# A change to a kernel

A Trainium2 kernel in raw Bass. Each change is traced through the code before it is run; then its result is given, and at the end why.

## The inputs

From the reference program:

~~~python
kernel_name = 'mk_sandwich_d1_jaxref_r8_6a6fe5'
~~~

The reference program's inputs, by name, type and shape:

~~~text
L0_attn_x: float32 [4, 512, 128]
L0_attn_w_qkv: float32 [384, 128]
L0_attn_w_out: float32 [128, 128]
L0_ffn_router_w: float32 [128, 8]
L0_ffn_w1: float32 [8, 128, 128]
L0_ffn_w2: float32 [8, 128, 128]
L0_ffn_shared_gate_up: float32 [128, 256]
L0_ffn_shared_down: float32 [128, 128]
L0_ffn_shared_gate_w: float32 [128, 1]
~~~

## The kernel

This version passes the check below. Parts that the changes do not touch are left out, as marked.

~~~python
import math
from contextlib import ExitStack
import concourse.bass as bass
from concourse import mybir
F32 = mybir.dt.float32
F32R = mybir.dt.float32r
U32 = mybir.dt.uint32
ACT = mybir.ActivationFunctionType
ALU = mybir.AluOpType
AX = mybir.AxisListType
P = 128
B, T, D = 4, 512, 128
NT = T // P
HT = NT // 2
TH = T // 2
H, HD = 16, 8
G = 4
HG = H // G
KEYS = 64
KB = NT * KEYS
# ... lines 21 to 24 left out
VW = 32
QSCALE = float(HD) ** -0.5
EPS = 1e-5
ADDED = 4
TANH = 4
MROW = 96
C_ID = 0
# ... lines 32 to 39 stand in the diff
        return 1
    return 4 + n % 2 if n < E + 2 else (2, 4, 3)[(n - E - 2) % 3]
def output_bank(m, tile=0):
    if m == (E + 1) * B - 1 and tile >= HT:
        return 0
    return (3, 0)[m % 2] if m < E + 1 else 5 + (m - E - 1) % 3
def scalar_k(b, k):
# ... lines 47 to 55 left out
def program(nc, x, w_qkvT, w_outT, router_w, w1, w2, gate_up, down, gate_w, xp, consts, out):
    with ExitStack() as ctx:
# ... lines 58 to 61 left out
        cst = sb("cst", [P, C_END])
        sel = sb("sel", [P, G, 8, 32], F32R)
# ... lines 64 to 66 left out
        xTh = sb("xTh", [P, T], F32R)
        xTl = sb("xTl", [P, T], F32R)
# ... lines 69 to 72 left out
        qch = sb("qch", [P, T], F32R)
        qcl = sb("qcl", [P, T], F32R)
# ... lines 75 to 78 left out
        Qs = sb("Qs", [P, 2, G, T], F32R)
        Ks = sb("Ks", [P, G, KB], F32R)
        Kb = sb("Kb", [P, 2, G, NT, HG, KEYS], F32R)
        Vb = sb("Vb", [P, 2, NT, H // 2, VW])
        AVs = sb("AVs", [P, 2, 2 * P])
        kone = sb("kone", [P, G, HG, KEYS], F32R)
        negm = sb("negm", [P, 2, NT, H])
        Mq = sb("Mq", [P, 2, NT, P], F32R)
        Pr = sb("Pr", [P, 4, 4, P])
        rden = sb("rden", [P, 2, 2, H, 2])
        Y = sb("Y", [P, NT, D])
        O = sb("O", [P, 2, NT, D])
        oT = sb("oT", [P, T])
        TR = sb("TR", [P, B, NT, D])
        X3 = sb("X3", [P, NT, D])
        XH = sb("XH", [P, B, T], F32R)
        XL = sb("XL", [P, B, T], F32R)
        w1n = sb("w1n", [P, E, D])
        w1h = sb("w1h", [P, E, D], F32R)
# ... lines 98 to 106 left out
        hs0 = sb("hs0", [P, 4, T])
# ... lines 108 to 127 left out
        RS = sb("RS", [P, 4, B, NT])
        NM = sb("NM", [P, 4, B, NT])
        nhalf = sb("nhalf", [P, NT])
        warm = sb("warm", [P, 1])
        base = sb("base", [P, NT, E + 1])
        ps = [ctx.enter_context(nc.psum_tensor(f"bank{i}", [P, 512], F32)) for i in range(8)]
        S1, S2 = ps[0:2], ps[2:4]
# ... lines 135 to 141 stand in the diff
                 "nx dl ez sm pb m8 i8 eq cw sg "
                 "yc h th_s sh0 sh hp ys ya yb pa fa f1 f2 mh_s step").split()
        S = {n: sem(n) for n in names}
        ld_x = [sem(f"ld_x{b}") for b in range(B)]
        ld_xp = [sem(f"ld_xp{b}") for b in range(B)]
        st, ag, ve, pw, nm = ([sem(f"{n}{k}") for k in range(4)] for n in ("st", "ag", "ve", "pw", "nm"))
        stored = [sem(f"stored{b}") for b in range(B)]
        ld_x0 = [sem(f"ld_x0_{h}") for h in range(2)]
        kdma = [sem(f"kdma{u}") for u in range(2)]
        ident = cst[:, C_ID:C_ID + P]
# ... lines 152 to 154 left out
        def bank(t, n, w=P):
            return t[:, 0:n * w].rearrange("p (n w) -> p n w", n=n)
        def y_bank(b):
            return PA if b + 1 < B - 1 else S1[0]
        def x3_bank(b):
            return PA if b + 2 < B - 1 else S1[1]
# ... lines 161 to 170 left out
        def _(sp):
# ... lines 172 to 179 left out
            sp.dma_start(w1n[:], w1.rearrange("e d f -> d e f")).then_inc(S["ld_w1"], 16)
# ... lines 181 to 185 left out
            sp.wait_ge(S["kones"], 1)
            for u in range(2):
                for s in range(NT):
                    sp.dma_start(Kb[MROW:P, u, :, s].bitcast(F32), kone[MROW:P].bitcast(F32)).then_inc(kdma[u], 16)
            for b in range(B - 1):
                sp.wait_ge(S["f2"], NT * (b + 1))
                sp.dma_start(out_v[b], FO[:, b % 2]).then_inc(stored[b], 16)
            for h in range(2):
                sp.wait_ge(S["f2"], NT * (B - 1) + HT * (h + 1))
                sp.dma_start(out_v[B - 1][:, HT * h:HT * (h + 1)],
                             FO[:, (B - 1) % 2, HT * h:HT * (h + 1)]).then_inc(stored[B - 1], 16)
            for b in range(B):
# ... lines 198 to 209 stand in the diff
            def key_columns(b):
                if b >= 1:
                    pool.wait_ge(S["v_ps"], b)
                for to, src, done in ((xkh, xTh, "xh"), (xkl, xTl, "xl")):
                    pool.wait_ge(S[done], b + 2)
                    nc.gpsimd.tensor_copy(
                        to[:].rearrange("p s (two k) -> p s two k", two=2),
                        src[:, 0:T:2].rearrange("p (s k) -> p s k", s=NT).unsqueeze(2)
                        .to_broadcast([P, NT, 2, KEYS])).then_inc(S["xk"], 1)
            def router_exp(b):
                pool.wait_ge(S["base_set"], 2)
                pool.wait_ge(S["dl"], 2 * (b + 1))
                nc.gpsimd.tensor_tensor(EX[:, b], base[:], DL[:, b], ALU.pow).then_inc(S["ez"], 2)
            def powers_0(h):
                t0, t1 = HT * h, HT * (h + 1)
# ... lines 225 to 252 stand in the diff
            w_low(gul[:], gun[:], guh[:], S["guhs"], 1, S["guls"])
            def add_weighted(b):
                for j in (1, 2) if b < B - 1 else (1,):
                    pool.wait_ge(S["yb"], weighted((E + 1) * b + 2 * j + 2)[1])
                    if j == 2:
                        pool.wait_ge(S["pa"], 2 * b + 1)
                    nc.gpsimd.tensor_tensor(Tm[:, 0], Tm[:, 0], Tm[:, j], ALU.add).then_inc(S["pa"], 1)
            for i in range(B):
                if i >= 1:
                    powers(1, i - 1)
                if i + 2 < B:
                    key_columns(i + 2)
                if i == 0:
                    powers(0, 3)
                if i >= 1:
# ... lines 268 to 274 stand in the diff
                powers(3, b)
                if b == 0:
                    powers(1, B - 1)
                    powers(2, B - 1)
                if b == 1:
                    router_exp(B - 1)
                add_weighted(b + 1)
            for h in range(2):
                pool.wait_ge(ve[3], B + h)
                nc.gpsimd.tensor_tensor(RS[:, 3, B - 1, HT * h:HT * (h + 1)], VE[:, 3, B - 1, HT * h:HT * (h + 1)],
                                        nhalf[:, 0:HT], ALU.pow).then_inc(pw[3], 1)
# ... lines 286 to 294 stand in the diff
                return mm(out_, wh, vl, start=False, stop=True)
            def x_T_0(h):
                if h == 0:
                    pe.wait_ge(S["ld_cst"], 16)
                for t in range(HT):
                    pe.wait_ge(S["xn"], HT * h + t + 1)
                    i = tp((PA, PBk)[h][:, t * P:(t + 1) * P], XN[:, 0, HT * h + t], ident)
                i.then_inc(S["xT_ps"], 1)
            def qkv_0(h):
                pe.wait_ge(S["xh"], h + 1)
                pe.wait_ge(S["xl"], h + 1)
                if h == 0:
                    pe.wait_ge(S["wTh"], 1)
                    pe.wait_ge(S["wTl"], 1)
                t0, t1 = TH * h, TH * (h + 1)
                split3((PD, S2[1])[h][:, 0:KH], wqkvh[:, 1], wqkvl[:, 1],
                       xTh[:, t0:t1:2], xTl[:, t0:t1:2]).then_inc(S["kc"], 1)
                split3((PC, S2[0])[h][:, 0:TH], wqkvh[:, 0], wqkvl[:, 0],
                       xTh[:, t0:t1], xTl[:, t0:t1]).then_inc(S["qc"], 1)
            def select_k_0(h):
                if h == 0:
                    pe.wait_ge(S["selr"], 2)
                pe.wait_ge(S["kh"], h + 1)
                pe.wait_ge(S["kl"], h + 1)
                for g in range(G):
                    o = (PA, PBk)[h][0:MROW, g * KH:(g + 1) * KH]
                    mm(o, sel[:, g, 4:7], kch[:, KH * h:KH * (h + 1)], start=True, stop=False)
                    i = mm(o, sel[:, g, 5:8], kcl[:, KH * h:KH * (h + 1)], start=False, stop=True)
                i.then_inc(S["ks_ps"], 1)
            def select_q_0(h, pair):
                pe.wait_ge(S["qh"], h + 1)
                pe.wait_ge(S["ql"], h + 1)
                for j in range(2):
                    o = ((PC, PD), S2)[h][pair][0:MROW, j * TH:(j + 1) * TH]
                    mm(o, sel[:, 2 * pair + j, 0:3], qch[:, TH * h:TH * (h + 1)], start=True, stop=False)
                    i = mm(o, sel[:, 2 * pair + j, 2:5], qcl[:, TH * h:TH * (h + 1)], start=False, stop=True)
                i.then_inc(S["qs_ps"], 1)
            def x_T(b):
                pe.wait_ge(*((S["ks"], 1) if b == 1 else (S["qs_a"], 3 * b + 1)))
                if b >= 3:
                    pe.wait_ge(S["yc"], b - 2)
                for t in range(NT):
                    pe.wait_ge(S["xn"], NT * b + t + 1)
                    i = tp(PA[:, t * P:(t + 1) * P], XN[:, b % 2, t], ident)
                i.then_inc(S["xT_ps"], 1)
# ... lines 340 to 346 stand in the diff
                pe.wait_ge(S["kh"], b + 2)
                pe.wait_ge(S["kl"], b + 2)
                for half in range(2):
                    if half == 1:
                        pe.wait_ge(S["qh"], b + 2)
                        pe.wait_ge(S["ql"], b + 2)
                    for g in (0, 1):
                        o = (PA, PBk)[half][0:MROW, g * KB:(g + 1) * KB]
                        mm(o, sel[:, 2 * half + g, 4:7], kch[:], start=True, stop=False)
                        i = mm(o, sel[:, 2 * half + g, 5:8], kcl[:], start=False, stop=True)
                    i.then_inc(S["ks_ps"], 1)
            def select_q(b, g):
                if g < 2:
                    pe.wait_ge(S["ks"], 2 * b + g + 1)
                else:
                    pe.wait_ge(S["qs_a"], 3 * b + g)
                o = (PA, PBk)[g % 2][0:MROW, :]
# ... lines 364 to 373 stand in the diff
                i.then_inc(S["v_ps"], 1)
            def scores_q(b, s, halves=(0, 1)):
                for half in halves:
                    n = (b * NT + s) * 2 + half
                    if b == 0:
                        pe.wait_ge(S["qs_a"], 2 * (s // HT) + half + 1)
                        pe.wait_ge(S["kb_d"], HG * (s // HT + 1))
                    elif half == 0:
                        pe.wait_ge(S["qs_a"], 3 * b + 3)
                        pe.wait_ge(S["kb_d"], HG * (b + 2))
                    else:
                        pe.wait_ge(S["qs_a"], 3 * b + 4)
                        pe.wait_ge(S["qs_d"], b)
                    if n >= 2:
                        pe.wait_ge(S["mx"], n - 1)
                    for j in range(2):
                        g = 2 * half + j
                        i = mm(S1[n % 2][:, j * 256:(j + 1) * 256], Qs[0:MROW, b % 2, g, s * P:(s + 1) * P],
                               Kb[0:MROW, b % 2, g, s], start=True, stop=True)
                    i.then_inc(S["s1"], 1)
            def max_T(b):
                pe.wait_ge(S["mq"], 2 * (b + 1))
                if b >= 1:
                    pe.wait_ge(S["avc"], NT * b)
                for s in range(NT):
                    i = tp(PC[:, s * P:(s + 1) * P], Mq[:, b % 2, s].bitcast(F32), ident)
                i.then_inc(S["mT_ps"], 1)
            def scores_k(b, s, halves=(0, 1)):
                for half in halves:
                    n = (b * NT + s) * 2 + half
                    pe.wait_ge(*((S["mev_d"], b + 1) if half else (S["mev_a"], 2 * b + 2)))
                    if b < 2 and s == 0 and half == 0:
                        pe.wait_ge(kdma[b], 16 * NT)
                    if n >= 2:
                        pe.wait_ge(S["ex"], n if b == B - 1 else n - 1)
                    for j in range(4):
                        g, pr = 2 * half + j // 2, j % 2
                        i = mm(S2[s2_bank(n)][:, j * P:(j + 1) * P],
                               Kb[:, b % 2, g, s, 2 * pr:2 * pr + 2],
                               Qs[:, b % 2, g, s * P:(s + 1) * P], start=True, stop=True)
                    i.then_inc(S["s2"], 1)
            def attend(b, s):
                if s == 0:
                    pe.wait_ge(S["mev_a"], 2 * b + 2)
# ... lines 418 to 424 stand in the diff
                    for j in range(4):
                        i = mm(PC[j * VW:(j + 1) * VW, (s % 2) * 2 * P + half * P:(s % 2) * 2 * P + (half + 1) * P],
                               Vb[:, b % 2, s, half * 4 + j], Pr[:, n % 4, j], start=True, stop=True)
# ... lines 428 to 435 stand in the diff
                    c = (s % 2) * 2 * P + half * P
                    i = tp(PD[:, c:c + P], AVs[:, s % 2, half * P:(half + 1) * P], ident)
                i.then_inc(S["at"], 1)
            def output_T(b):
                pe.wait_ge(S["on"], 2 * (b + 1))
                for s in range(NT):
                    i = tp(PD[:, s * P:(s + 1) * P], O[:, b % 2, s], ident)
                i.then_inc(S["oT_ps"], 1)
            def project(b):
                pe.wait_ge(S["oTs"], b + 1)
                if b == 0:
                    pe.wait_ge(S["ld_wout"], 16)
                if b < B - 2:
                    pe.wait_ge(S["qs_a"], 3 * (b + 3) + 1)
# ... lines 450 to 453 left out
                for s in range(NT):
                    i = mm(y_bank(b)[:, s * P:(s + 1) * P], oT[:, s * P:(s + 1) * P], woT[:], start=True, stop=True)
                i.then_inc(S["y"], 1)
            def moe_in(b):
# ... lines 458 to 464 left out
                for s in range(NT):
                    i = tp(x3_bank(b)[:, s * P:(s + 1) * P], X3[:, s], ident)
                i.then_inc(S["x3T_ps"], 1)
            def router(b):
# ... lines 469 to 471 left out
                pe.wait_ge(S["rwls"], 1)
                for s in range(NT):
                    xh, xl = XH[:, b, s * P:(s + 1) * P], XL[:, b, s * P:(s + 1) * P]
                    o = x3_bank(b)[:, s * RC:(s + 1) * RC]
                    mm(o, xh, rwh[:], start=True, stop=False)
                    mm(o, xh, rwl[:], start=False, stop=False)
# ... lines 478 to 514 stand in the diff
                scores_k(i, 1)
                attend(i, 0)
                scores_q(i + 1, 1)
                if i >= 2:
                    moe_in(i - 2)
                values(i + 1)
                if p1:
                    x_T(i + 2)
                scores_k(i, 2)
# ... lines 524 to 530 left out
                scores_k(i, 3)
# ... lines 532 to 539 left out
            def hidden(n, wh, wl, b):
                if b == 0:
                    if n == 0:
                        pe.wait_ge(S["vb"], 2 * B)
                        pe.wait_ge(S["qs_a"], 3 * B + 1)
# ... lines 545 to 566 left out
            def outputs(n, lhs, w):
# ... lines 568 to 574 left out
                elif n < E + 4:
                    pe.wait_ge(*((S["sh"], made(0, E - 1)[1]), (S["avc"], NT * B), (S["oTs"], B))[n - E - 1])
# ... lines 577 to 580 left out
                for s in range(NT):
                    i = mm(ps[output_bank(n, s)][:, s * P:(s + 1) * P], lhs[:, s * P:(s + 1) * P], w,
# ... lines 583 to 590 left out
            def expert_h(b, e):
                hidden((E + 2) * b + 2 + e, w1h[:, e], w1l[:, e], b)
# ... lines 593 to 599 left out
            for n_ in ("w1hs", "w1ls", "guhs", "guls"):
# ... lines 601 to 603 left out
            max_T(i)
# ... lines 605 to 607 left out
            scores_k(i, 0, (0,))
            up(0)
            project(i - 1)
            scores_k(i, 0, (1,))
            expert_h(0, 0)
            scores_k(i, 1, (0,))
            shared_o(0)
            scores_k(i, 1, (1,))
# ... lines 616 to 618 left out
            scores_k(i, 2, (0,))
            expert_o(0, 0)
            scores_k(i, 2, (1,))
# ... lines 622 to 624 left out
            scores_k(i, 3, (0,))
            expert_o(0, 1)
            scores_k(i, 3, (1,))
# ... lines 628 to 665 left out
        def _(act):
            A = nc.scalar.activation
            act.dma_start(XP[:, 0, 0:HT], xp_v[0][:, 0:HT]).then_inc(ld_x0[0], 16)
            act.dma_start(cst[:], consts).then_inc(S["ld_cst"], 16)
            def normalise_x_0(h):
                act.wait_ge(nm[0], h + 1)
                act.wait_ge(ld_x0[h], 16)
                for t in range(HT * h, HT * (h + 1)):
                    A(XN[:, 0, t], XP[:, 0, t], ACT.Identity, scale=RS[:, 0, 0, t:t + 1],
                      bias=NM[:, 0, 0, t:t + 1]).then_inc(S["xn"], 1)
            def x_high_0(h):
                act.wait_ge(S["xT_ps"], h + 1)
                A(xTh[:, TH * h:TH * (h + 1)], (PA, PBk)[h][:, 0:TH], ACT.Copy).then_inc(S["xh"], 1)
            def k_high_0(h):
                act.wait_ge(S["kc"], h + 1)
                A(kch[:, KH * h:KH * (h + 1)], (PD, S2[1])[h][:, 0:KH], ACT.Copy).then_inc(S["kh"], 1)
            def q_high_0(h):
                act.wait_ge(S["qc"], h + 1)
                A(qch[:, TH * h:TH * (h + 1)], (PC, S2[0])[h][:, 0:TH], ACT.Copy, scale=QSCALE).then_inc(S["qh"], 1)
            def k_rows_0(h):
                act.wait_ge(S["ks_ps"], h + 1)
                A(Ks[0:MROW, :, KH * h:KH * (h + 1)], (PA, PBk)[h][0:MROW, :].rearrange("p (g n) -> p g n", g=G),
                  ACT.Copy).then_inc(S["ks"], 1)
            def q_rows_0(h, pair):
                act.wait_ge(S["qs_ps"], 2 * h + pair + 1)
                A(Qs[0:MROW, 0, 2 * pair:2 * pair + 2, TH * h:TH * (h + 1)],
                  ((PC, PD), S2)[h][pair][0:MROW, :].rearrange("p (g n) -> p g n", g=2),
                  ACT.Copy).then_inc(S["qs_a"], 1)
            def normalise_x(b):
                act.wait_ge(nm[0], b + 2)
                act.wait_ge(ld_xp[b], 16)
                if b >= 2:
                    act.wait_ge(S["xT_ps"], b)
                for t in range(NT):
                    A(XN[:, b % 2, t], XP[:, b, t], ACT.Identity, scale=RS[:, 0, b, t:t + 1],
                      bias=NM[:, 0, b, t:t + 1]).then_inc(S["xn"], 1)
            def x_high(b):
                act.wait_ge(S["xT_ps"], b + 2)
                act.wait_ge(*((S["qc"], 2) if b == 1 else (S["kc"], b + 1)))
                act.wait_ge(S["xk"], 2 * b)
                A(xTh[:], PA[:], ACT.Copy).then_inc(S["xh"], 1)
            def max_rows(b):
                act.wait_ge(S["mT_ps"], b + 1)
                if b >= 2:
                    act.wait_ge(S["s2"], 8 * (b - 1))
                for g in range(2):
                    A(Qs[MROW:P, b % 2, g], PC[MROW:P, 0:T], ACT.Copy).then_inc(S["mev_a"], 1)
            def qk_high(b):
                act.wait_ge(S["qc"], b + 2)
                act.wait_ge(S["qs_ps"], G * b)
                A(qch[:], PBk[:], ACT.Copy, scale=QSCALE).then_inc(S["qh"], 1)
                act.wait_ge(S["kc"], b + 2)
                act.wait_ge(S["ks_ps"], 2 * b)
                A(kch[:], PA[:, 0:KB], ACT.Copy).then_inc(S["kh"], 1)
            def o_copy(b):
# ... lines 721 to 723 left out
                A(oT[:], PD[:], ACT.Copy).then_inc(S["oTs"], 1)
            def y_copy(b):
# ... lines 726 to 728 left out
                A(Y[:], bank(y_bank(b), NT), ACT.Copy).then_inc(S["yc"], 1)
            def q_rows(b, g):
                if b >= 2:
                    act.wait_ge(S["s2"], 8 * (b - 1))
                act.wait_ge(S["qs_ps"], G * b + g + 1)
                A(Qs[0:MROW, b % 2, g], (PA, PBk)[g % 2][0:MROW, :], ACT.Copy).then_inc(S["qs_a"], 1)
            def k_rows(b, half):
                act.wait_ge(S["ks_ps"], 2 * b + half + 1)
                act.wait_ge(S["kb_d"], HG * (b + 1))
                A(Ks[0:MROW, 2 * half:2 * half + 2], (PA, PBk)[half][0:MROW, :].rearrange(
                    "p (g n) -> p g n", g=2), ACT.Copy).then_inc(S["ks"], 1)
# ... lines 740 to 749 stand in the diff
                      scale=cst[:, C_VM + j:C_VM + j + 1]).then_inc(S["vb"], 1)
            def attended(b, s):
                n = NT * b + s
                act.wait_ge(S["pv"], n + 1)
                if n >= 2:
                    act.wait_ge(S["at"], n - 1)
                A(AVs[:, s % 2], PC[:, (s % 2) * 2 * P:(s % 2 + 1) * 2 * P], ACT.Copy).then_inc(S["avc"], 1)
            def exps(b, s, halves=(0, 1)):
                for half in halves:
                    n = (b * NT + s) * 2 + half
                    act.wait_ge(S["s2"], n + 1)
                    if n >= 4:
                        act.wait_ge(S["pv"], (n - 4) // 2 + 1)
                    A(Pr[:, n % 4], bank(S2[s2_bank(n)], 4), ACT.Exp).then_inc(S["ex"], 1)
            def normalise_3(b, tiles=range(NT)):
# ... lines 765 to 767 left out
                for t in tiles:
                    A(X3[:, t], TR[:, b, t], ACT.Identity, scale=RS[:, 2, b, t:t + 1],
                      bias=NM[:, 2, b, t:t + 1]).then_inc(S["x3n"], 1)
            def x3_high(b):
                act.wait_ge(S["x3T_ps"], b + 1)
                A(XH[:, b], x3_bank(b)[:], ACT.Copy).then_inc(S["x3h"], 1)
            def router_exp(b):
                act.wait_ge(S["dl"], 2 * (b + 1))
                A(EX[:, b, :, 0:E], DL[:, b, :, 0:E], ACT.Exp).then_inc(S["ez"], 1)
# ... lines 777 to 787 stand in the diff
            k_high_0(0)
            q_high_0(0)
            x_high_0(1)
            k_rows_0(0)
            k_high_0(1)
# ... lines 793 to 804 stand in the diff
            act.wait_ge(S["ld_gu"], 16)
            A(guh[:], gun[:], ACT.Copy).then_inc(S["guhs"], 1)
# ... lines 807 to 829 stand in the diff
                if p1:
                    x_high(i + 2)
                exps(i, 2)
                attended(i, 1)
                exps(i, 3)
                if p1:
                    qk_high(i + 2)
                attended(i, 2)
                if p1:
                    k_rows(i + 2, 0)
                    k_rows(i + 2, 1)
# ... lines 841 to 846 stand in the diff
                    router_exp(i - 2)
            def tanh(k):
                n, m = (0, 0) if k < 0 else (k + 2, k + 1)
                act.wait_ge(S["h"], n + 1)
                if m == 0:
                    act.wait_ge(S["s2"], 8 * (B - 1))
                if m >= 2:
                    act.wait_ge(S["sh0"], m - 1)
                A(th[:, m % 2], ps[hidden_bank(n)][:], ACT.Tanh, scale=0.5).then_inc(S["th_s"], 1)
            def silu(b, k):
# ... lines 857 to 869 left out
                A((hs0 if b == 0 else hs)[:, k % 3 if k >= 0 else 3], ps[hidden_bank(n)][:],
                  ACT.Silu).then_inc(S["sh"], 1)
            def weight(b, k):
# ... lines 873 to 881 left out
                for t in range(NT):
                    A(acc[:, b, t] if k < 0 else Tm[:, k // 2, t], ps[output_bank(n)][:, t * P:(t + 1) * P], ACT.Copy,
                      scale=SG[:, b, t:t + 1] if k < 0 else CW[:, b, t, k:k + 1]).then_inc(S["yb"], 1)
            def finish_out(b, t0=0, t1=NT):
# ... lines 886 to 888 left out
                for t in range(t0, t1):
                    act.wait_ge(S["f1"], NT * b + t + 1)
                    A(FO[:, b % 2, t], acc[:, b, t], ACT.Identity, bias=mh[:, b, t:t + 1]).then_inc(S["f2"], 1)
            i = B - 1
            max_rows(i)
            tanh(-1)
            o_copy(i - 1)
            exps(i, 0, (0,))
            x3_high(i - 2)
            y_copy(i - 1)
            exps(i, 0, (1,))
            tanh(0)
            exps(i, 1)
# ... lines 902 to 904 left out
            exps(i, 2)
# ... lines 906 to 908 left out
            exps(i, 3)
# ... lines 910 to 944 left out
        def _(dve):
# ... lines 946 to 963 left out
            def neg_mean_0(h):
                t0, t1 = HT * h, HT * (h + 1)
                dve.wait_ge(pw[0], h + 1)
                V.scalar_tensor_tensor(out=NM[:, 0, 0, t0:t1], in0=MV[:, 0, 0, t0:t1, 0], scalar=-1.0,
                                       in1=RS[:, 0, 0, t0:t1], op0=ALU.mult, op1=ALU.mult).then_inc(nm[0], 1)
            def x_low_0(h):
                t0, t1 = TH * h, TH * (h + 1)
                dve.wait_ge(S["xh"], h + 1)
                V.tensor_tensor(xTl[:, t0:t1], (PA, PBk)[h][:, 0:TH], xTh[:, t0:t1].bitcast(F32),
                                ALU.subtract).then_inc(S["xl"], 1)
            def k_low_0(h):
                n0, n1 = KH * h, KH * (h + 1)
                dve.wait_ge(S["kh"], h + 1)
                V.tensor_tensor(kcl[:, n0:n1], (PD, S2[1])[h][:, 0:KH], kch[:, n0:n1].bitcast(F32),
                                ALU.subtract).then_inc(S["kl"], 1)
            def q_low_0(h):
                t0, t1 = TH * h, TH * (h + 1)
                dve.wait_ge(S["qh"], h + 1)
# ... lines 982 to 990 stand in the diff
                                    cst[0:MROW, C_HM + j:C_HM + j + 1], None, ALU.mult).then_inc(S["kb_d"], 1)
            def neg_mean(k, b):
                dve.wait_ge(pw[k], b + 2 if k == 0 else b + 1)
                V.scalar_tensor_tensor(out=NM[:, k, b], in0=MV[:, k, b, :, 0], scalar=-1.0, in1=RS[:, k, b],
                                       op0=ALU.mult, op1=ALU.mult).then_inc(nm[k], 1)
            def weights_low():
                dve.wait_ge(S["wTh"], 1)
                V.tensor_tensor(wqkvl[:], wqkv_n[:], wqkvh[:].bitcast(F32), ALU.subtract).then_inc(S["wTl"], 1)
            def stats_x(b):
                dve.wait_ge(ld_xp[b], 16)
                stats(0, b, [XP[:, b, t] for t in range(NT)])
            def x_low(b):
                dve.wait_ge(S["xh"], b + 2)
                dve.wait_ge(*((S["qc"], 2) if b == 1 else (S["kc"], b + 1)))
                dve.wait_ge(S["xk"], 2 * b)
                V.tensor_tensor(xTl[:], PA[:], xTh[:].bitcast(F32), ALU.subtract).then_inc(S["xl"], 1)
            def qk_low(b):
                dve.wait_ge(S["qh"], b + 2)
                V.scalar_tensor_tensor(out=qcl[:], in0=PBk[:], scalar=QSCALE, in1=qch[:].bitcast(F32),
# ... lines 1010 to 1020 stand in the diff
            def max_rows(b):
                dve.wait_ge(S["mev_a"], 2 * b + 1)
                if b >= 2:
                    dve.wait_ge(S["s2"], 8 * (b - 1))
                V.tensor_copy(Qs[MROW:P, b % 2, 2:4], Qs[MROW:P, b % 2, 0:1].bitcast(F32)
                              .to_broadcast([P - MROW, 2, T])).then_inc(S["mev_d"], 1)
            def q_rows(b):
                if b >= 2:
                    dve.wait_ge(S["s2"], 8 * (b - 1))
                dve.wait_ge(S["qs_ps"], G * b + G)
                V.tensor_copy(Qs[0:MROW, b % 2, G - 1], PBk[0:MROW, :]).then_inc(S["qs_d"], 1)
            def maxima(b, s):
                for half in range(2):
                    n = (b * NT + s) * 2 + half
                    dve.wait_ge(S["s1"], n + 1)
                    V.tensor_reduce(negm[:, b % 2, s, 8 * half:8 * half + 8], bank(S1[n % 2], 8, KEYS), AX.X,
                                    ALU.max, negate=True).then_inc(S["mx"], 1)
            def max_split(b):
                dve.wait_ge(S["mx"], 8 * (b + 1))
                if b == 0:
                    dve.wait_ge(S["mzero"], 1)
                V.tensor_copy(Mq[:, b % 2, :, MROW:MROW + H], negm[:, b % 2]).then_inc(S["mq"], 1)
                dve.wait_ge(S["mq"], 2 * b + 1)
                V.tensor_tensor(Mq[:, b % 2, :, MROW + H:P], negm[:, b % 2],
                                Mq[:, b % 2, :, MROW:MROW + H].bitcast(F32), ALU.subtract).then_inc(S["mq"], 1)
            def divide(b, c):
                dve.wait_ge(S["at"], NT * b + 2 * c + 2)
                o = PD[:].rearrange("p (j w) -> p j w", w=VW)
                V.reciprocal(rden[:, b % 2, c], o[:, :, 2 * HD:2 * HD + 2]).then_inc(S["rd"], 1)
                dve.wait_ge(S["rd"], 2 * b + c + 1)
                V.tensor_tensor(O[:, b % 2, 2 * c:2 * c + 2].rearrange("p s (j two d) -> p (s j) two d", two=2, d=HD),
                                o[:, :, 0:2 * HD].rearrange("p j (two d) -> p j two d", two=2),
                                rden[:, b % 2, c].unsqueeze(3).to_broadcast([P, H, 2, HD]),
                                ALU.mult).then_inc(S["on"], 1)
            def residual(b):
                dve.wait_ge(S["yc"], b + 1)
                stats(1, b, [Y[:, t] for t in range(NT)])
            def residual2(b):
                neg_mean(1, b)
                dve.wait_ge(ld_x[b], 16)
                for t in range(NT):
                    V.scalar_tensor_tensor(out=TR[:, b, t], in0=Y[:, t], scalar=RS[:, 1, b, t:t + 1],
# ... lines 1063 to 1068 left out
            def route(b):
# ... lines 1070 to 1074 left out
                V.tensor_tensor(DL[:, b, :, 0:E], LG[:, b, :, 0:E], nmx[:, b, 0].unsqueeze(2).to_broadcast([P, NT, E]),
                                ALU.add).then_inc(S["dl"], 1)
                V.tensor_copy(DL[:, b, :, E:E + 1], LG[:, b, :, E:E + 1]).then_inc(S["dl"], 1)
            def route2(b):
                def wide(a):
                    return a.unsqueeze(2).to_broadcast([P, NT, E])
# ... lines 1081 to 1094 left out
                iota = cst[:, C_IO:C_IO + E].unsqueeze(1).to_broadcast([P, NT, E])
                for j in range(2):
                    V.tensor_tensor(EQ[:, b, j], iota, wide(I8[:, b, :, j]), ALU.is_equal).then_inc(S["eq"], 1)
                dve.wait_ge(S["eq"], 2 * (b + 1))
                link(V.tensor_tensor(EQ[:, b, 0], EQ[:, b, 0], EQ[:, b, 1], ALU.add))
                half = TANH if b == 0 else 0
                for e0, e1, c in ((0, half, 0.5), (half, E, 1.0)):
                    if e1 > e0:
# ... lines 1103 to 1113 stand in the diff
            gather(0, 1)
            x_low_0(0)
            k_low_0(0)
            q_low_0(0)
# ... lines 1118 to 1144 stand in the diff
                    x3_low(i - 2)
                if p1:
                    x_low(i + 2)
                maxima(i + 1, 2)
                if i >= 1:
                    residual2(i - 1)
                if p1:
                    qk_low(i + 2)
                if i == 0:
                    stats_x(3)
# ... lines 1155 to 1161 left out
                maxima(i + 1, 3)
                max_split(i + 1)
                if p1:
                    k_blocks(i + 2)
# ... lines 1166 to 1226 left out
            max_rows(i)
# ... lines 1228 to 1286 left out
def constants():
    import numpy as np
    c = np.zeros((P, C_END), np.float32)
    eye = np.eye(P, dtype=np.float32)
    c[:, C_ID:C_ID + P] = eye
    p = np.arange(P)
    for h in range(HG):
        c[:MROW, C_HM + h] = (p[:MROW] % 32) // HD == h
    for h in range(H):
        c[MROW:, C_ONE + h] = (p[MROW:] - MROW) % H == h
# ... lines 1297 to 1303 stand in the diff
    import numpy as np
    rows = -(-T // SNAKE)
    grid = np.arange(rows * SNAKE).reshape(rows, SNAKE)
    grid[1::2] = grid[1::2, ::-1]
    flat = grid.reshape(-1)
    return flat[flat < T]
_INS = ["L0_attn_x", "L0_attn_w_qkv", "L0_attn_w_out", "L0_ffn_router_w", "L0_ffn_w1", "L0_ffn_w2",
        "L0_ffn_shared_gate_up", "L0_ffn_shared_down", "L0_ffn_shared_gate_w"]
def kernel(**inputs):
# ... lines 1313 to 1318 left out
    for n in ("L0_attn_w_qkv", "L0_attn_w_out"):
        laid[n] = laid[n].T
# ... lines 1321 to 1325 left out
    out = nc.dram_tensor("out", (B, T, D), F32, kind="ExternalOutput").ap()
# ... lines 1327 to 1329 left out
~~~

## The check

Each version is built for the chip and then run in the instruction-level simulator with its race detector on. The run must end, and the outputs must be finite and agree with the reference within bounds. A version can fail by a data race, a semaphore race, a deadlock, NaN or inf, wrong values, a read of memory that it has not written, or a refusal by the build. The simulator fills memory that was never written with NaN and refuses most reads of bytes that still belong to an earlier tile. The race detector takes semaphore waits and drains, with what follows from them, as order. Queue order serves between TensorE's matmuls and transposes, except in the row-tile case below; on another engine it does not order a compute instruction's write after an earlier compute instruction's read, whatever the distance. It also counts as data races, when nothing orders them, two engines on one PSUM bank and 32-partition quadrant, reads included; two matmuls from different row tiles of one tiling mode into one bank and quadrant; and two Pool instructions in which different Q7 cores both read or both write the same 16 partitions, the cores being counted from each operand's start partition. A wait on an engine's compute instruction covers its earlier compute instructions. Most reads of SBUF or PSUM bytes last written under another tensor's name are refused, padding included.

## Change 1, to the kernel above

~~~diff
--- before.py
+++ after.py
@@ -32,8 +32,7 @@
 C_HM = C_ID + P
 C_ONE = C_HM + HG
 C_VM = C_ONE + G * HG
-C_VB = C_VM + 2
-C_IO = C_VB + VW
+C_IO = C_VM + 2
 C_END = C_IO + E
 def hidden_bank(n):
     if n == E + 4:
@@ -135,7 +134,7 @@
         PA, PBk = ps[4], ps[5]
         PC, PD = ps[6], ps[7]
         names = ("yz selz ld_cst ld_wqkv ld_wout ld_w1 ld_w2 ld_gu ld_dwn ld_rw "
-                 "selr kones vones mzero nhalf_set base_set wTh wTl "
+                 "selr kones vzero vones mzero nhalf_set base_set wTh wTl "
                  "w1hs w1ls guhs guls rwhs rwls rwz "
                  "xn xT_ps xh xl qc xk qh ql kc kh kl v_ps vb qs_ps qs_a qs_d ks_ps ks kb_d "
                  "s1 mx mq mT_ps mev_a mev_d s2 ex pv avc at rd on oT_ps oTs y tr x3n x3T_ps x3h x3l rt lg "
@@ -198,12 +197,16 @@
                 sp.wait_ge(stored[b], 16 if b < B - 1 else 32)
         @block.gpsimd
         def _(pool):
-            nc.gpsimd.memset(sel[:].bitcast(F32), 0.0).then_inc(S["selz"], 1)
             nc.gpsimd.memset(nhalf[:], -0.5).then_inc(S["nhalf_set"], 1)
             nc.gpsimd.memset(base[:, :, 0:E], math.e).then_inc(S["base_set"], 1)
             nc.gpsimd.memset(base[:, :, E:E + 1], 1 / math.e).then_inc(S["base_set"], 1)
             nc.gpsimd.memset(rwn[:, E + 1:RC], 0.0).then_inc(S["rwz"], 1)
-            nc.gpsimd.memset(Mq[:].bitcast(F32), 0.0).then_inc(S["mzero"], 1)
+            nc.gpsimd.memset(Vb[:], 0.0).then_inc(S["vzero"], 1)
+            pool.wait_ge(S["vzero"], 1)
+            for j in range(2):
+                for u in range(2):
+                    nc.gpsimd.memset(Vb[KEYS * j:KEYS * (j + 1), u, :, :, 2 * HD + j:2 * HD + j + 1],
+                                     1.0).then_inc(S["vones"], 1)
             def w_low(lo, full, hi, hs_, n, signal):
                 pool.wait_ge(hs_, n)
                 nc.gpsimd.tensor_tensor(lo, full, hi.bitcast(F32), ALU.subtract).then_inc(signal, 1)
@@ -225,28 +228,16 @@
                 pool.wait_ge(ve[0], h + 1)
                 if h == 0:
                     pool.wait_ge(S["nhalf_set"], 1)
+                    pool.wait_ge(S["vones"], 4)
                 nc.gpsimd.tensor_tensor(RS[:, 0, 0, t0:t1], VE[:, 0, 0, t0:t1], nhalf[:, t0:t1],
                                         ALU.pow).then_inc(pw[0], 1)
-            def select_rows():
-                pool.wait_ge(S["selz"], 1)
-                pool.wait_ge(S["ld_cst"], 16)
-                eye = ident.rearrange("p (g c) -> p g c", g=G).unsqueeze(2).to_broadcast([P, G, 2, 32])
-                nc.gpsimd.tensor_copy(sel[:, :, 0:2], eye).then_inc(S["selr"], 1)
-                nc.gpsimd.tensor_copy(sel[:, :, 4:8:2], eye).then_inc(S["selr"], 1)
-            def value_ones():
-                for u in range(2):
-                    nc.gpsimd.tensor_copy(Vb[:, u].rearrange("p s j c -> p (s j) c"),
-                                          cst[:, C_VB:C_VB + VW].unsqueeze(1)
-                                          .to_broadcast([P, NT * H // 2, VW])).then_inc(S["vones"], 1)
             def powers(k, b):
                 pool.wait_ge(ve[k], b + 2 if k == 0 else b + 1)
                 nc.gpsimd.tensor_tensor(RS[:, k, b], VE[:, k, b], nhalf[:], ALU.pow).then_inc(pw[k], 1)
             powers_0(0)
             powers_0(1)
-            select_rows()
             powers(0, 1)
             key_columns(0)
-            value_ones()
             key_columns(1)
             powers(0, 2)
             w_low(rwl[:], rwn[:], rwh[:], S["rwhs"], 1, S["rwls"])
@@ -268,7 +259,7 @@
                     powers(2, i - 1)
                 if i == B - 1:
                     add_weighted(0)
-                if i == 0:
+                if i == 1:
                     w_low(w1l[:], w1n[:], w1h[:], S["w1hs"], 1, S["w1ls"])
             router_exp(B - 2)
             for b in range(B - 1):
@@ -286,9 +277,9 @@
         @block.tensor
         def _(pe):
             mm, tp = nc.tensor.matmul, nc.tensor.transpose
-            def warm_up(n, width=T):
+            def warm_up(n, width, to=S1[0]):
                 for _ in range(n):
-                    mm(S1[0][:, 0:width], Y[:, 0], Y[:].rearrange("p t d -> p (t d)")[:, 0:width], start=True, stop=True)
+                    mm(to[:, 0:width], Y[:, 0], Y[:].rearrange("p t d -> p (t d)")[:, 0:width], start=True, stop=True)
             def split3(out_, wh, wl, vh, vl):
                 mm(out_, wh, vh, start=True, stop=False)
                 mm(out_, wl, vh, start=False, stop=False)
@@ -340,7 +331,7 @@
             def qkv(b):
                 pe.wait_ge(S["xh"], b + 2)
                 pe.wait_ge(S["xl"], b + 2)
-                pe.wait_ge(S["vb"], 2 * b)
+                pe.wait_ge(*((S["ks"], 2) if b == 1 else (S["vb"], 2 * b)))
                 split3(PBk[:], wqkvh[:, 0], wqkvl[:, 0], xTh[:], xTl[:]).then_inc(S["qc"], 1)
                 split3(PA[:, 0:KB], wqkvh[:, 1], wqkvl[:, 1], xTh[:, 0:T:2], xTl[:, 0:T:2]).then_inc(S["kc"], 1)
             def select_k(b):
@@ -364,10 +355,10 @@
                 mm(o, sel[:, g, 0:3], qch[:], start=True, stop=False)
                 mm(o, sel[:, g, 2:5], qcl[:], start=False, stop=True).then_inc(S["qs_ps"], 1)
             def values(b):
-                pe.wait_ge(*((S["qs_d"], b) if b else (S["ks"], 2)))
+                pe.wait_ge(*((S["qs_d"], b) if b else (S["qs_a"], 2)))
                 pe.wait_ge(S["xk"], 2 * b + 2)
                 for s in range(NT):
-                    o = PBk[:, s * P:(s + 1) * P]
+                    o = (PBk if b else PD)[:, s * P:(s + 1) * P]
                     mm(o, xkh[:, s], wqkvh[:, 2], start=True, stop=False)
                     mm(o, xkh[:, s], wqkvl[:, 2], start=False, stop=False)
                     i = mm(o, xkl[:, s], wqkvh[:, 2], start=False, stop=True)
@@ -418,7 +409,7 @@
                 if NT * b + s >= 1:
                     pe.wait_ge(S["avc"], NT * b + s)
                 pe.wait_ge(S["vb"], 2 * (b + 1))
-                pe.wait_ge(S["vones"], 2)
+                pe.wait_ge(S["vones"], 4)
                 for half in range(2):
                     n = (b * NT + s) * 2 + half
                     pe.wait_ge(S["ex"], n + 1)
@@ -428,8 +419,8 @@
                 i.then_inc(S["pv"], 1)
             def attend_T(b, s):
                 pe.wait_ge(S["avc"], NT * b + s + 1)
-                if s == 0 and b >= 1:
-                    pe.wait_ge(S["oTs"], b)
+                if s == 0:
+                    pe.wait_ge(*((S["oTs"], b) if b else (S["vb"], 2)))
                 if s == 2:
                     pe.wait_ge(S["on"], 2 * b + 1)
                 for half in range(2):
@@ -478,37 +469,47 @@
                     i = mm(o, xl, rwh[:], start=False, stop=True)
                 i.then_inc(S["rt"], 1)
             pe.wait_ge(S["yz"], 1)
-            warm_up(7, TH)
+            warm_up(6, TH)
             x_T_0(0)
-            warm_up(2, TH)
+            warm_up(1, TH)
             qkv_0(0)
             x_T_0(1)
+            warm_up(1, TH)
             select_k_0(0)
             qkv_0(1)
             select_q_0(0, 0)
             select_q_0(0, 1)
+            select_k_0(1)
             warm_up(1, TH)
             scores_q(0, 0)
-            select_k_0(1)
             select_q_0(1, 0)
             select_q_0(1, 1)
+            x_T(1)
+            values(0)
             scores_q(0, 1)
-            values(0)
-            x_T(1)
+            warm_up(1, TH, S2[0])
             scores_q(0, 2)
             qkv(1)
             scores_q(0, 3)
             select_k(1)
+            warm_up(2, TH, S2[0])
             for i in range(B - 1):
                 p1 = i + 2 < B
-                select_q(i + 1, 0)
-                max_T(i)
+                if i == 0:
+                    max_T(i)
+                    select_q(i + 1, 0)
+                else:
+                    select_q(i + 1, 0)
+                    max_T(i)
                 select_q(i + 1, 1)
+                if i == 0:
+                    scores_k(i, 0)
                 if i >= 1:
                     output_T(i - 1)
                 select_q(i + 1, 2)
                 select_q(i + 1, 3)
-                scores_k(i, 0)
+                if i >= 1:
+                    scores_k(i, 0)
                 scores_q(i + 1, 0)
                 if i >= 1:
                     project(i - 1)
@@ -740,10 +741,10 @@
             def v_blocks(b):
                 act.wait_ge(S["v_ps"], b + 1)
                 if b == 0:
-                    act.wait_ge(S["vones"], 2)
+                    act.wait_ge(S["vones"], 4)
                 if b >= 2:
                     act.wait_ge(S["pv"], NT * (b - 1))
-                v = PBk[:].rearrange("p (j two c) -> p j two c", two=2, c=HD)
+                v = (PBk if b else PD)[:].rearrange("p (j two c) -> p j two c", two=2, c=HD)
                 o = Vb[:, b % 2].rearrange("p s j c -> p (s j) c")
                 for j in range(2):
                     A(o[:, :, j * HD:(j + 1) * HD], v[:, :, j], ACT.Copy,
@@ -777,11 +778,13 @@
                 A(EX[:, b, :, E:E + 1], DL[:, b, :, E:E + 1], ACT.Exp, scale=-1.0).then_inc(S["ez"], 1)
             act.wait_ge(S["nhalf_set"], 1)
             A(warm[:], nhalf[:, 0:1], ACT.Exp)
-            act.wait_ge(S["ld_cst"], 16)
-            A(kone[MROW:P], cst[MROW:P, C_ONE:C_ONE + G * HG].rearrange("p (g h) -> p g h", g=G).unsqueeze(3)
-              .to_broadcast([P - MROW, G, HG, KEYS]), ACT.Copy).then_inc(S["kones"], 1)
             act.wait_ge(S["ld_wqkv"], 16)
             A(wqkvh[:], wqkv_n[:], ACT.Copy).then_inc(S["wTh"], 1)
+            act.wait_ge(S["ld_cst"], 16)
+            act.wait_ge(S["selz"], 1)
+            eye = ident.rearrange("p (g c) -> p g c", g=G).unsqueeze(2).to_broadcast([P, G, 2, 32])
+            A(sel[:, :, 0:2], eye, ACT.Copy).then_inc(S["selr"], 1)
+            A(sel[:, :, 4:8:2], eye, ACT.Copy).then_inc(S["selr"], 1)
             normalise_x_0(0)
             x_high_0(0)
             normalise_x_0(1)
@@ -793,12 +796,14 @@
             q_high_0(1)
             q_rows_0(0, 0)
             q_rows_0(0, 1)
+            normalise_x(1)
             k_rows_0(1)
+            x_high(1)
             q_rows_0(1, 0)
             q_rows_0(1, 1)
-            normalise_x(1)
+            A(kone[MROW:P], cst[MROW:P, C_ONE:C_ONE + G * HG].rearrange("p (g h) -> p g h", g=G).unsqueeze(3)
+              .to_broadcast([P - MROW, G, HG, KEYS]), ACT.Copy).then_inc(S["kones"], 1)
             v_blocks(0)
-            x_high(1)
             act.wait_ge(S["ld_rw"], 32)
             act.wait_ge(S["rwz"], 1)
             A(rwh[:], rwn[:], ACT.Copy).then_inc(S["rwhs"], 1)
@@ -807,23 +812,26 @@
             qk_high(1)
             k_rows(1, 0)
             k_rows(1, 1)
-            act.wait_ge(S["ld_w1"], 16)
-            A(w1h[:], w1n[:], ACT.Copy).then_inc(S["w1hs"], 1)
             for i in range(B - 1):
                 p1 = i + 2 < B
-                q_rows(i + 1, 0)
-                max_rows(i)
-                for g in range(1, G - 1):
-                    q_rows(i + 1, g)
-                if i >= 1:
+                if i == 0:
+                    max_rows(i)
+                    q_rows(i + 1, 0)
+                    q_rows(i + 1, 1)
+                    exps(i, 0)
+                    q_rows(i + 1, 2)
+                else:
+                    q_rows(i + 1, 0)
+                    max_rows(i)
+                    for g in range(1, G - 1):
+                        q_rows(i + 1, g)
                     o_copy(i - 1)
-                exps(i, 0)
-                if i == 0:
-                    normalise_x(2)
-                if i >= 1:
+                    exps(i, 0)
                     y_copy(i - 1)
                 exps(i, 1)
                 attended(i, 0)
+                if i == 0:
+                    normalise_x(2)
                 if i >= 2:
                     x3_high(i - 2)
                 v_blocks(i + 1)
@@ -841,6 +849,8 @@
                 attended(i, 3)
                 if i == 0:
                     normalise_x(3)
+                    act.wait_ge(S["ld_w1"], 16)
+                    A(w1h[:], w1n[:], ACT.Copy).then_inc(S["w1hs"], 1)
                 if i >= 1:
                     normalise_3(i - 1)
                 if i >= 2:
@@ -982,9 +992,9 @@
                 V.scalar_tensor_tensor(out=qcl[:, t0:t1], in0=(PC, S2[0])[h][:, 0:TH], scalar=QSCALE,
                                        in1=qch[:, t0:t1].bitcast(F32),
                                        op0=ALU.mult, op1=ALU.subtract).then_inc(S["ql"], 1)
-            def k_blocks_0(h):
+            def k_blocks_0(h, heads):
                 dve.wait_ge(S["ks"], h + 1)
-                for j in range(HG):
+                for j in heads:
                     V.tensor_scalar(Kb[0:MROW, 0, :, HT * h:HT * (h + 1), j],
                                     Ks[0:MROW, :, KH * h:KH * (h + 1)].bitcast(F32)
                                     .rearrange("p g (s k) -> p g s k", k=KEYS),
@@ -1010,11 +1020,11 @@
                                        op0=ALU.mult, op1=ALU.subtract).then_inc(S["ql"], 1)
                 dve.wait_ge(S["kh"], b + 2)
                 V.tensor_tensor(kcl[:], PA[:, 0:KB], kch[:].bitcast(F32), ALU.subtract).then_inc(S["kl"], 1)
-            def k_blocks(b):
+            def k_blocks(b, heads=range(HG)):
                 dve.wait_ge(S["ks"], 2 * b + 2)
                 if b >= 2:
                     dve.wait_ge(S["s2"], 8 * (b - 1))
-                for h in range(HG):
+                for h in heads:
                     V.tensor_scalar(Kb[0:MROW, b % 2, :, :, h].rearrange("p g s k -> p (g s) k"),
                                     Ks[0:MROW].bitcast(F32).rearrange("p g (s k) -> p (g s) k", k=KEYS),
                                     cst[0:MROW, C_HM + h:C_HM + h + 1], None, ALU.mult).then_inc(S["kb_d"], 1)
@@ -1103,11 +1113,13 @@
                         V.scalar_tensor_tensor(out=CW[:, b, :, e0:e1], in0=EQ[:, b, 0, :, e0:e1], scalar=c,
                                                in1=PB[:, b, :, e0:e1], op0=ALU.mult, op1=ALU.mult).then_inc(S["cw"], 1)
             V.memset(Y[:], 0.0).then_inc(S["yz"], 1)
+            V.memset(sel[:].bitcast(F32), 0.0).then_inc(S["selz"], 1)
+            V.memset(Mq[:].bitcast(F32), 0.0).then_inc(S["mzero"], 1)
             for h in range(2):
                 dve.wait_ge(ld_x0[h], 16)
                 stats(0, 0, [XP[:, 0, t] for t in range(NT)], HT * h, HT * (h + 1))
+            neg_mean_0(0)
             weights_low()
-            neg_mean_0(0)
             dve.wait_ge(ld_xp[1], 16)
             spread(0, 1, [XP[:, 1, t] for t in range(NT)])
             neg_mean_0(1)
@@ -1118,27 +1130,31 @@
             neg_mean(0, 1)
             x_low_0(1)
             dve.wait_ge(S["ld_cst"], 16)
-            k_blocks_0(0)
+            k_blocks_0(0, (0, 1))
             k_low_0(1)
             q_low_0(1)
+            k_blocks_0(0, (2, 3))
             maxima(0, 0)
-            k_blocks_0(1)
+            k_blocks_0(1, range(HG))
             maxima(0, 1)
             x_low(1)
             maxima(0, 2)
             qk_low(1)
             maxima(0, 3)
             max_split(0)
-            k_blocks(1)
-            stats_x(2)
+            k_blocks(1, (0, 1))
             for i in range(B - 1):
                 p1 = i + 2 < B
                 max_rows(i)
+                if i == 0:
+                    k_blocks(1, (2, 3))
                 q_rows(i + 1)
+                maxima(i + 1, 0)
+                if i == 0:
+                    stats_x(2)
+                maxima(i + 1, 1)
                 if i == 0:
                     neg_mean(0, 2)
-                maxima(i + 1, 0)
-                maxima(i + 1, 1)
                 if i >= 1:
                     residual(i - 1)
                 if i >= 2:
@@ -1297,7 +1313,6 @@
     for j in range(2):
         half = (p // KEYS == j).astype(np.float32)
         c[:, C_VM + j] = half
-        c[:, C_VB + 2 * HD + j] = half
     c[:, C_IO:C_IO + E] = np.arange(E)
     return c
 def snake_order():
~~~

### Trace

1. Hunks in order.
- Constants: `C_VB` goes, `C_IO = C_VM + 2`; `cst` shrinks by 32 columns.
- New semaphore `vzero`.
- Pool: memsets of `sel` and `Mq` go; `Vb` gets a zero memset, then four memsets of 1.0 (`vones` up to 4).
- `powers_0` waits `vones` 4; `select_rows` and `value_ones` go; `w1l` moves to i == 1.
- PE: `warm_up` gets a bank argument; `qkv(1)` waits `ks` 2; `values(0)` moves to PD (bank 7) and waits `qs_a` 2; `attend` waits `vones` 4; `attend_T(0, 0)` waits `vb` 2.
- PE start-up order changes, with warm-ups into `S2[0]` (bank 2); `max_T(0)` and `scores_k(0, 0)` move earlier.
- ACT: `v_blocks(0)` reads PD; `sel` is filled here; `kone`, `normalise_x(1)`, `x_high(1)`, `w1h` move; the i == 0 order changes.
- DVE: `k_blocks_0` and `k_blocks` are split by head; `sel` and `Mq` are zeroed here; `stats_x(2)` and `neg_mean(0, 2)` move.
- `constants()` drops the `C_VB` columns.

2. Constants. Do the removed columns still have a reader? The only printed reader was `value_ones`, now gone. `C_IO` and `C_END` are symbolic in the kernel and in `constants()`. They agree.

3. `Vb` contents. Old columns 16 and 17 held the half masks and the rest were 0. New: zero everywhere, then 1.0 at column 16 on partitions 0-63 and at column 17 on 64-127, for u = 0, 1. The values are the same.
Do Pool cores clash? The j = 1 memsets start at partition 64, so counted from there core 0 serves 64-79, which core 4 served in the zero memset. `pool.wait_ge(S["vzero"], 1)` separates those and covers earlier Pool work. The j = 0 and j = 1 memsets touch different partitions. Afterwards `pool.wait_ge(S["vones"], 4)` stands before the next printed Pool compute. The readers `attend` and `v_blocks` wait for 4, the total. Closed.

4. `sel` and `Mq`. DVE zeroes `sel` and raises `selz`; ACT waits `selz` 1 and `ld_cst` 16 before two copies, shape [128, 4, 2, 32] on both sides. PE waits `selr` 2 in `select_k_0(0)`, ahead of every other `sel` reader. Slots 0, 1, 4 and 6 hold the identity as before. `max_split(0)` waits `mzero` 1. Both hold.

5. `kone` moves behind `q_rows_0(1, 1)`. SP waits `kones` 1, then issues four DMAs per u; `scores_k` waits `kdma[b]` at 64, the full count. DVE and `scores_q` touch only partitions 0-95 of `Kb` meanwhile. No overlap arises.

6. PE start-up, first part, with banks.
- `x_T_0(0)` PA, `qkv_0(0)` PD and PC, `x_T_0(1)` PBk.
- `select_k_0(0)` PA: its readers were met through `xh` 1 and `xl` 1.
- `qkv_0(1)`: `S2[1]` takes k, `S2[0]` takes q.
- `select_q_0(0, 0)` PC after `qh` 1 and `ql` 1; `select_q_0(0, 1)` PD after `kh` 1 and `kl` 1.
- `select_k_0(1)` PBk after `xh` 2 and `xl` 2.
- `scores_q(0, 0)`: banks 0 and 1 after `qs_a` 1, 2 and `kb_d` 4.
- `select_q_0(1, 0)` writes `S2[0]`, bank 2, after `qh` 2 and `ql` 2, raising `qs_ps` to 3; `select_q_0(1, 1)` writes bank 3, `qs_ps` 4.
- `x_T(1)` PA after `ks` 1, which is `k_rows_0(0)`, PA's last reader.
- `values(0)` PD after `qs_a` 2, which is `q_rows_0(0, 1)`, PD's last reader.
Each write so far has its wait.

7. Next come `scores_q(0, 1)` and `warm_up(1, TH, S2[0])`. The warm-up writes `to[:, 0:width]`, all 128 partitions and 256 columns of bank 2, and has no wait of its own. Is the earlier content of bank 2 consumed by then?
The content is from `select_q_0(1, 0)`; its reader is ACT's `q_rows_0(1, 0)`, `A(Qs[0:MROW, 0, 0:2, 256:512], S2[0][0:MROW, :] ...)`, which raises `qs_a` to 3.
In `scores_q(0, 1)` s // HT = 0, so its waits are `qs_a` 1 and 2, and `kb_d` 4. For n = 2 and 3 they add `mx` 1 and 2. None asks for `qs_a` 3; that comes only in `scores_q(0, 2)`, issued after the warm-up.

8. Could an indirect chain order it? PE's waits so far reach these points.
- On ACT, `xn` 8 is the last tile of `normalise_x(1)`. After it ACT runs `k_rows_0(1)`, `x_high(1)`, then `q_rows_0(1, 0)`. So the furthest ACT point met lies three calls before the read.
- `mx` 2 is DVE's `maxima(0, 0)`. Before it DVE waited on `qh` 2, `kh` 2 and `ks` 1, all earlier on ACT than `q_rows_0(1, 0)`.
- `xk` 2 is Pool's `key_columns(0)`, which waits `xh` 2 and `xl` 2, earlier still.
Nothing orders the warm-up matmul after the ACT read. ACT also still has `x_high(1)`, which itself waits for `xT_ps` 3 from `x_T(1)`, so the read comes late and the overlap is realistic.
The Trainium skill's PSUM page says a TensorE write and a ScalarE read of one bank and quadrant must be kept apart by semaphore, and that the hardware does not arbitrate. Partitions 0-95 are shared, quadrants 0 to 2. If the warm-up lands first, `Qs` for tiles 2 and 3 takes zeros in groups 0 and 1, `Y` being zero then.

9. Remaining places, briefly.
- `warm_up(2, TH, S2[0])` after `select_k(1)`: `scores_q(0, 2)` has waited `qs_a` 3 and 4 by then. Ordered.
- `qkv(1)`: PBk after `ks` 2 (`k_rows_0(1)`), PA after `xh` 3 and `xl` 3. Ordered.
- `attend_T(0, 0)` writes PD after `vb` 2, the PD reader. Ordered.
- i = 0: `scores_k(0, 0)` waits `mev_a` 2, then `mev_d` 1; DVE `max_rows(0)` needs only `mev_a` 1; ACT reaches `exps(0, 0)` after `q_rows(1, 1)`, which PE feeds before `scores_k`. No cycle.
- `k_blocks(1)` halves: `k_rows(1, ...)` waits `kb_d` 8, met before them; `scores_q(1, 0)` waits 12, met after both.
- `w1h` then `w1l`: Pool waits `w1hs` at i == 1, after ACT's i == 0 body. The order holds.
- `s2_bank` is left out, so exact banks of `scores_k` are not checked; step 7 does not depend on them.

10. Weighing. One fault stands: the first warm-up into `S2[0]` is unordered with `q_rows_0(1, 0)`'s read of the same bank, on every schedule as far as waits go. Wrong values would be its consequence, but the detector meets the conflicting access at start-up, well before any output is compared. No deadlock or build refusal was found ahead of it. The forecast is a data race on PSUM bank 2.

Verdict before the run: it fails with a data race (chance of passing: 4 in 100).

### Result

The version failed with a data race.

~~~text
PsumBankConflict: PSUM bank conflict (core 0): Activation READ(bank2) and the earlier PE WRITE(bank2) both use PSUM bank 2, partitions 0-31, and nothing orders them: the earlier instruction is PE instruction #82 and engine Activation is only synchronized with PE instructions through #65.
Prior Instruction I-314 :  PE Matmult out=[dt.float32@bank2_set:[[512, 128], [1, 256]]] in=[dt.float32@Y_set:[[512, 128], [1, 256]], dt.float32@Y_set:[[512, 128], [1, 128]]] start_tensor_calc=True stop_tensor_calc=True tile_size=(128, 128) tile_position=(0, 0) 
Current Instruction I-1669 : ACT Activation wait:S[qs_ps]>=3 out=[dt.float32r@Qs_set+256:[[4096, 96], [512, 2], [1, 256]]] in=[dt.float32@bank2_set:[[512, 96], [1, 512]], 0, 1, 0] func=ActivationFunctionType.Copy  update:S[qs_a]++1
~~~

## Trying a fix

Steps 7 and 8 found it. PE instruction #82, the 256-column matmul on `Y`, is `warm_up(1, TH, S2[0])`; the Activation read waiting `qs_ps` 3 is `q_rows_0(1, 0)`, synchronized only through PE #65. The warm-up must wait for that read, `qs_a` 3; the later `S2[0]` warm-ups already follow it.

~~~diff
--- before.py
+++ after.py
@@ -488,4 +488,5 @@
             values(0)
             scores_q(0, 1)
+            pe.wait_ge(S["qs_a"], 3)
             warm_up(1, TH, S2[0])
             scores_q(0, 2)
~~~

`qs_a` 3 is raised by the conflicting read, and DVE's read of bank 2 is already met through `ql` 2. A cycle is the new risk: ACT first passes `k_rows_0(1)` and `x_high(1)`, whose PE inputs, including `x_T(1)`, are issued before this wait, and `xk` 2 needs no later PE work. `scores_q(0, 2)` asks for the same count next. A hidden fault in the reordered start-up or in a left-out line remains possible. Chance of passing: 90 in 100.

The patched version passed the check.

The pass confirms that the new wait for `qs_a` 3 leaves no race or cycle the check can find; the patched version was not run on a chip. It cures the fault, and `scores_q(0, 2)` needed that count anyway. Given up is the warm-up's overlap with ACT's copy of bank 2. Issued after `scores_q(0, 2)`, the warm-up would be ordered without a new wait.

## Why change 1 failed

The deciding rule is in the check and the Trainium skill's PSUM page: two engines on one bank and quadrant need a semaphore order. Before the change no matmul into `S2[0]` stood between `select_q_0(1, 0)` and the wait for `qs_a` 3 in `scores_q(0, 2)`.

A chip could be harmed (not run): the page says collisions are not arbitrated, and with `start=True` and `Y` zero, a warm-up that lands before the read erases columns 0-255.

The trace in hindsight. The forecast was right, by the right cause. Step 7 decided it by listing the waits of `scores_q(0, 1)`; step 8 closed the indirect chains.

Step 8 is false in "takes zeros in groups 0 and 1": the warm-up writes 256 columns, which is `j = 0`, group 0 only; group 1 lies in columns 256-511. Step 3 calls `v_blocks` a reader of `Vb`, but it writes columns 0-15 there; its wait for `vones` 4 holds all the same.

The result settles step 7's question: the message names that warm-up and that read, with the write first. The patched version's pass supports step 9's finding of no cycle. Step 9 left `s2_bank` unchecked, and the finding did not rest on it.

To carry over. When a matmul, a dummy one included, is aimed at a PSUM bank, check that the waits already passed on TensorE cover every earlier read or write by another engine in the bank and quadrants it writes; a wait in the next call comes too late.
